# A change to a kernel

A Trainium2 kernel in Tile for eight cores. Each change is traced through the code before it is run; then its result is given, and at the end why.

## The kernel

This version passes the check below.

~~~python
import contextlib
import numpy as np
import concourse.bass as bass
import concourse.tile as tile
from concourse import mybir
from concourse.masks import make_identity
from concourse.libnrt import (
    PhysicalAddress,
    get_dma_mask_from_physical,
    logical_to_physical_core_id,
)
BF = mybir.dt.bfloat16
F16 = mybir.dt.float16
F32 = mybir.dt.float32
AF = mybir.ActivationFunctionType
OP = mybir.AluOpType
ET = mybir.EngineType
EPS = 1e-5
NT = 4
D = 512
KT = 4
E = 8
R = 8
def input_shard_spec():
    return {"L0_attn_X": ("core_a", ("core_b", "hbm"), None)}
def _tables():
    inv = 1.0 / 10000.0 ** (np.arange(0, 256, 2, dtype=np.float32) / np.float32(256))
    ang = (np.arange(2048, dtype=np.float32)[:, None] * inv[None, :]).astype(np.float32)
    cos, sin = np.cos(ang), np.sin(ang)
    ta = np.zeros((R, 128, 1040), np.float32)
    tb = np.zeros((R, 128, 2, 512), np.float32)
    for r in range(R):
        q = r % 4
        cs = np.stack([cos, sin], 1)[q * 512 : q * 512 + 512]
        ta[r, :, :1024] = cs.reshape(4, 128, 2, 128).transpose(1, 0, 2, 3).reshape(128, 1024)
        ta[r, :, 1032:1040] = np.arange(8)
        ta[r, :, 1024:1032] = (np.arange(8) // 4 == r // 4).astype(np.float32)
        tb[r] = cs.transpose(2, 1, 0)
    return ta.astype(np.float16), tb.astype(np.float16)
def kernel(tc: tile.TileContext, ins: dict, outs: list) -> None:
    nc = tc.nc
    V, S, P, G, SY = nc.vector, nc.scalar, nc.tensor, nc.gpsimd, nc.sync
    ta_np, tb_np = _tables()
    ta_d = nc.inline_tensor(ta_np, name="rope_tok")
    tb_d = nc.inline_tensor(tb_np, name="rope_col")
    out = outs[0][:].rearrange("b s d -> (b s) d")
    W_in, W_out = ins["L0_attn_W_in"], ins["L0_attn_W_out"]
    with contextlib.ExitStack() as st:
        cst = st.enter_context(tc.sbuf_pool(name="cst", bufs=1))
        wk = st.enter_context(tc.sbuf_pool(name="wk", bufs=4))
        ps = st.enter_context(tc.psum_pool(name="ps", bufs=6))
        ptp = st.enter_context(tc.psum_pool(name="ptp", bufs=1))
        psm = st.enter_context(tc.psum_pool(name="psm", bufs=1))
        dr = st.enter_context(tc.tile_pool(name="dr", bufs=1, space=bass.MemoryType.DRAM))
        def c(shape, dt, name):
            return cst.tile(shape, dt, name=name)
        gt = [c([128, R, D], BF, f"gt{t}") for t in range(NT)]
        recv = c([128, R, KT], F32, "recv")
        cc = st.enter_context(
            tc.collective(
                replica_groups=[list(range(8))],
                shared_outs=[recv[:]] + [g[:] for g in gt],
                sems=1 + NT,
            )
        )
        st.enter_context(tc.manual_schedule())
        x = c([128, NT, D], BF, "x")
        xv = ins["L0_attn_X"][0].rearrange("(t p) d -> p t d", p=128)
        rows = c([1, 5120], BF, "rows")
        LW, LB, BI, SB, B1 = 0, 512, 1024, 2560, 3072
        wkk = c([128, KT, 512], BF, "wkk")
        wvv = c([128, KT, 512], BF, "wvv")
        def wload(dst, lo, k0, k1):
            return dict(
                out=dst[:, k0:k1],
                in_=W_in[k0 * 128 : k1 * 128, lo : lo + 512].rearrange("(k p) c -> p k c", p=128),
            )
        SY.dma_start(out=x[:, 0], in_=xv[:, 0])
        S.dma_start(**wload(wkk, 512, 0, 2))
        SY.dma_start(out=x[:, 1], in_=xv[:, 1])
        S.dma_start(**wload(wkk, 512, 2, 4))
        SY.dma_start(out=x[:, 2:4], in_=xv[:, 2:4])
        SY.dma_start(**wload(wvv, 1024, 0, 4))
        pid = SY.partition_id()
        ta = c([128, 1040], F16, "ta")
        SY.dma_start(out=ta[:], in_=ta_d[bass.ds(pid, 1)].rearrange("o p f -> (o p) f"))
        wq = c([128, KT, 512], BF, "wq")
        SY.dma_start(out=wq[:], in_=W_in[:, 0:512].rearrange("(k p) c -> p k c", p=128))
        wo = c([128, KT, 512], BF, "wo")
        SY.dma_start(out=wo[:, 0:2], in_=W_out[0:256].rearrange("(f two) c -> f two c", two=2))
        SY.dma_start(out=rows[:, SB : SB + 512], in_=ins["L0_ffn_shared_b1"][:].unsqueeze(0))
        SY.dma_start(
            out=rows[:, B1 : B1 + 2048], in_=ins["L0_ffn_b1"][:].rearrange("e h -> (e h)").unsqueeze(0)
        )
        bo = c([1, 512], BF, "bo")
        SY.dma_start(out=bo[:], in_=ins["L0_attn_b_out"][:].unsqueeze(0))
        SY.dma_start(out=wo[:, 2:4], in_=W_out[256:512].rearrange("(k f) c -> f k c", k=2))
        tb = c([128, 2, 512], F16, "tb")
        SY.dma_start(out=tb[:], in_=tb_d[bass.ds(pid, 1)].rearrange("o p a f -> (o p) a f"))
        sw1 = c([128, KT, 512], BF, "sw1")
        SY.dma_start(out=sw1[:], in_=ins["L0_ffn_shared_w1"][:].rearrange("(k p) c -> p k c", p=128))
        gw = c([128, KT, E], BF, "gw")
        SY.dma_start(out=gw[:], in_=ins["L0_ffn_gate_w"][:].rearrange("(k p) e -> p k e", p=128))
        w1 = c([128, E, KT, 256], BF, "w1")
        w2 = c([128, E, 2, 512], BF, "w2")
        for e in range(0, E, 4):
            SY.dma_start(
                out=w1[:, e : e + 4].rearrange("p e k h -> p (e k) h"),
                in_=ins["L0_ffn_w1"][e : e + 4].rearrange("e (k p) h -> p (e k) h", p=128),
            )
        b2 = c([9, 512], BF, "b2")
        SY.dma_start(out=b2[0:8], in_=ins["L0_ffn_b2"][:])
        SY.dma_start(out=b2[8:9], in_=ins["L0_ffn_shared_b2"][:].unsqueeze(0))
        sw2 = c([128, KT, 512], BF, "sw2")
        SY.dma_start(out=sw2[:], in_=ins["L0_ffn_shared_w2"][:].rearrange("(k p) c -> p k c", p=128))
        for e in range(0, E, 4):
            SY.dma_start(
                out=w2[:, e : e + 4].rearrange("p e k h -> p (e k) h"),
                in_=ins["L0_ffn_w2"][e : e + 4].rearrange("e (k p) d -> p (e k) d", p=128),
            )
        idt = c([128, 128], F16, "idt")
        make_identity(nc, idt[:])
        ident = idt[:]
        G.dma_start(out=rows[:, LW : LW + 512], in_=ins["L0_attn_ln_w"][:].unsqueeze(0))
        G.dma_start(out=rows[:, LB : LB + 512], in_=ins["L0_attn_ln_b"][:].unsqueeze(0))
        G.dma_start(out=rows[:, BI : BI + 1536], in_=ins["L0_attn_b_in"][:].unsqueeze(0))
        ones = c([128, 512], F16, "ones")
        V.memset(ones[:], 1.0)
        mh = c([128, 8], F32, "mh")
        V.memset(mh[:], -0.5)
        epst = c([128, 1], F32, "epst")
        V.memset(epst[:], EPS)
        g9 = c([128, NT, 9], F16, "g9")
        V.memset(g9[:, :, 8:9], 1.0)
        warm = c([128, 1], F32, "warm")
        S.activation(warm[:], mh[:, 0:1], AF.Gelu)
        dum = psm.tile([128, 512], F32, tag="sm", name="dum")
        for _ in range(9):
            P.matmul(dum[:], ones[:, 0:128], ones[:], start=True, stop=True)
        tp2 = ptp.tile([128, 2, KT, 128], F16, tag="tp", name="tp2")
        def columns(name, specs):
            n = len(specs)
            cp = psm.tile([128, n], F32, tag="sm", name=name + "_ps")
            for i, ap in enumerate(specs):
                P.matmul(cp[:, i : i + 1], ap, ones[0:1, 0:1], start=True, stop=True)
            o = c([128, n], F32, name)
            V.tensor_copy(o[:], cp[:])
            return o
        def rcols(o, n):
            return [rows[:, o + i * 128 : o + i * 128 + 128] for i in range(n)]
        mv = c([128, NT, 2], F32, "mv")
        s0 = c([128, NT], F32, "s0")
        hT = c([128, KT, 512], F16, "hT")
        hhs, kps, vps, rin, vss, prs = {}, {}, {}, {}, {}, {}
        def stats(t):
            s6 = wk.tile([128, 6], F32, name="s6")
            V.bn_stats(s6[:], x[:, t])
            V.bn_aggr(mv[:, t], s6[:])
            ve = wk.tile([128, 1], F32, name="ve")
            V.tensor_scalar(ve[:], mv[:, t, 1:2], 1.0 + EPS, EPS * EPS, OP.mult, OP.add)
            G.tensor_tensor(s0[:, t : t + 1], ve[:], mh[:, 0:1], OP.pow)
        def norm(t):
            hh = wk.tile([128, D], F16, name="hh")
            V.tensor_scalar(hh[:], x[:, t], mv[:, t, 0:1], s0[:, t : t + 1], OP.subtract, OP.mult)
            hhs[t] = hh
        def trans(t):
            for k in range(KT):
                P.transpose(tp2[:, t % 2, k], hhs[t][:, k * 128 : k * 128 + 128], ident)
        def hcopy(t, ks, eng):
            for k in ks:
                o, i = hT[:, k, t * 128 : t * 128 + 128], tp2[:, t % 2, k]
                if eng is V:
                    V.tensor_scalar(o, i, vt[:, k : k + 1], vt[:, 4 + k : 5 + k], OP.mult, OP.add)
                else:
                    S.activation(o, i, AF.Identity, bias=vt[:, 4 + k : 5 + k], scale=vt[:, k : k + 1])
        def kvmm(dst, w, off, t):
            dst[t] = ps.tile([128, 512], F32, tag="mm", name="kvp")
            for k in range(KT):
                P.matmul(dst[t][:], hT[:, k, t * 128 : t * 128 + 128], w[:, k], start=k == 0, stop=False)
            P.matmul(dst[t][:], ones[0:1, 0:128], rows[:, BI + off : BI + off + 512], start=False, stop=True)
        def kmm(t):
            kvmm(kps, wkk, 512, t)
        def vmm(t):
            kvmm(vps, wvv, 1024, t)
        def knorm(t):
            junk = wk.tile([128, 512], F16, name="junk")
            n2 = wk.tile([128, 1], F32, name="n2")
            S.activation(junk[:], kps[t][:], AF.Square, accum_out=n2[:])
            rin[t] = wk.tile([128, 1], F32, name="ri")
            G.tensor_tensor(rin[t][:], n2[:], mh[:, 0:1], OP.pow)
        def vscale(t):
            vss[t] = wk.tile([128, 512], F16, name="vs")
            S.activation(vss[t][:], vps[t][:], AF.Copy, scale=rin[t][:])
        def prods(t):
            kp, vs = kps[t], vss[t]
            ke = kp[:, 0:256].rearrange("p (f two) -> p two f", two=2)
            vve = vs[:, 0:256].rearrange("p (f two) -> p two f", two=2)
            pr = wk.tile([128, 3, 2, 128], F16, name="pr")
            V.tensor_tensor(pr[:, 0], ke, vve, OP.mult)
            V.scalar_tensor_tensor(pr[:, 1, 0], ke[:, 1], -1.0, vve[:, 0], OP.mult, OP.mult)
            V.tensor_tensor(pr[:, 1, 1], ke[:, 0], vve[:, 1], OP.mult)
            tt = ta[:, t * 256 : t * 256 + 256].rearrange("p (a f) -> p a f", a=2)
            V.tensor_tensor(
                pr[:, 0:2], pr[:, 0:2], tt.unsqueeze(2).to_broadcast([128, 2, 2, 128]), OP.mult
            )
            V.tensor_tensor(
                pr[:, 2], kp[:, 256:512].rearrange("p (a f) -> p a f", a=2),
                vs[:, 256:512].rearrange("p (a f) -> p a f", a=2), OP.mult,
            )
            prs[t] = pr
        def asum(t):
            pr = prs[t]
            for k in range(KT):
                o = ap_[:, k, t : t + 1]
                if k < 2:
                    P.matmul(o, pr[:, 0, k], ones[:, 0:1], start=True, stop=False)
                    P.matmul(o, pr[:, 1, k], ones[:, 0:1], start=False, stop=True)
                else:
                    P.matmul(o, pr[:, 2, k - 2], ones[:, 0:1], start=True, stop=True)
        us = {}
        def resid(t):
            us[t] = wk.tile([128, D], F16, name="u")
            V.tensor_scalar(us[t][:], x[:, t], mv[:, t, 0:1], r1[:, t : t + 1], OP.subtract, OP.mult)
        nwm = c([128, KT + 1], F32, "nwm")
        def wmean(k):
            junk = wk.tile([128, 512], F16, name="junk")
            S.activation(junk[:], wo[:, k], AF.Copy, scale=-1.0 / D, accum_out=nwm[:, k : k + 1])
        stats(0)
        stats(1)
        norm(0)
        vt = columns("vt", rcols(LW, 4) + rcols(LB, 4))
        trans(0)
        hcopy(0, (0, 1), V)
        hcopy(0, (2, 3), S)
        norm(1)
        kmm(0)
        trans(1)
        hcopy(1, (0, 1), V)
        hcopy(1, (2, 3), S)
        stats(2)
        stats(3)
        kmm(1)
        knorm(0)
        norm(2)
        vmm(0)
        trans(2)
        knorm(1)
        hcopy(2, (0, 1), V)
        hcopy(2, (2, 3), S)
        norm(3)
        vmm(1)
        trans(3)
        vscale(0)
        hcopy(3, (0, 1), V)
        hcopy(3, (2, 3), S)
        kmm(2)
        vscale(1)
        prods(0)
        knorm(2)
        vmm(2)
        vt2 = columns(
            "vt2",
            [rows[:, BI + k : BI + 256 : 2] for k in range(2)]
            + rcols(BI + 256, 2)
            + rcols(SB, 4)
            + rcols(B1, 16),
        )
        wmean(0)
        prods(1)
        kmm(3)
        wmean(1)
        vscale(2)
        vmm(3)
        ap_ = psm.tile([128, KT, NT], F32, tag="sm", name="ap_")
        asum(0)
        asum(1)
        knorm(3)
        prods(2)
        wmean(2)
        r1 = c([128, NT], F32, "r1")
        v1 = c([128, NT], F32, "v1")
        nmb = c([128, NT], F32, "nmb")
        V.tensor_scalar(v1[:], mv[:, :, 1], EPS, None, OP.add)
        G.tensor_tensor(r1[:], v1[:], mh[:, 0:NT], OP.pow)
        V.tensor_scalar(nmb[:], mv[:, :, 0], -(D**-0.5), None, OP.mult)
        vscale(3)
        prods(3)
        qb = c([128, 2, 512], F16, "qb")
        qT = c([128, KT, 512], F16, "qT")
        asb = c([128, KT], F32, "asb")
        def qmm(k):
            qp = ps.tile([128, 512], F32, tag="mm", name="qp")
            for dk in range(KT):
                if k < 2:
                    w = wq[:, dk, 0:256].rearrange("p (f two) -> p two f", two=2)[:, k]
                else:
                    w = wq[:, dk, k * 128 : k * 128 + 128]
                P.matmul(qp[:], w, hT[:, dk], start=dk == 0, stop=dk == KT - 1)
            o = qb[:, k] if k < 2 else qT[:, k]
            S.activation(o, qp[:], AF.Identity, bias=vt2[:, k : k + 1])
        cosT, sinT = tb[:, 0], tb[:, 1]
        q1, q2, q3, q4 = (c([128, 512], F16, f"q{i}") for i in range(4))
        qmm(0)
        asum(2)
        qmm(1)
        resid(0)
        asum(3)
        V.tensor_reduce(asb[:], ap_[:], mybir.AxisListType.X, OP.add)
        inc = cc.remote_dma_broadcast_einops(
            recv[:], asb[:], remote_sem=cc.sems[0], repeat="R p f -> S p R f"
        )
        qmm(2)
        V.tensor_tensor(q1[:], qb[:, 0], cosT, OP.mult)
        V.tensor_tensor(q4[:], qb[:, 0], sinT, OP.mult)
        V.tensor_tensor(q2[:], qb[:, 1], sinT, OP.mult)
        V.tensor_tensor(q3[:], qb[:, 1], cosT, OP.mult)
        qmm(3)
        V.tensor_tensor(qT[:, 0], q1[:], q2[:], OP.subtract)
        V.tensor_tensor(qT[:, 1], q3[:], q4[:], OP.add)
        wmean(3)
        junk = wk.tile([128, 512], F16, name="junk")
        S.activation(junk[0:1], bo[:], AF.Copy, scale=-1.0 / D, accum_out=nwm[0:1, KT : KT + 1])
        boc = c([1, 512], F16, "boc")
        V.tensor_scalar(boc[:], bo[:], nwm[0:1, KT : KT + 1], None, OP.add)
        yp = {}
        def ypre(t):
            yp[t] = ps.tile([128, 512], F32, tag="mm", name="y")
            P.matmul(yp[t][:], ident, us[t][:], start=True, stop=False)
            P.matmul(yp[t][:], ones[0:1, 0:128], boc[:], start=False, stop=False)
        resid(1)
        ypre(0)
        ypre(1)
        iota = c([128, 8], F32, "iota")
        V.tensor_copy(iota[:], ta[:, 1032:1040])
        mask = c([128, 8], F32, "mask")
        V.tensor_copy(mask[:], ta[:, 1024:1032])
        cc.wait_inc(cc.sems[0], inc, acquire=[recv[:]])
        am = c([128, R, KT], F32, "am")
        V.tensor_tensor(am[:], recv[:], mask[:].unsqueeze(2).to_broadcast([128, R, KT]), OP.mult)
        acol = c([128, 2 * KT], F32, "acol")
        V.tensor_reduce(
            acol[:, 0:KT], am[:].rearrange("p r k -> p k r"), mybir.AxisListType.X, OP.add
        )
        V.tensor_tensor(acol[:, KT:], acol[:, 0:KT], nwm[:, 0:KT], OP.mult)
        wg = c([128, KT, 512], F16, "wg")
        for k in range(KT):
            a, b = acol[:, k : k + 1], acol[:, KT + k : KT + k + 1]
            if k % 2 == 0:
                V.tensor_scalar(wg[:, k], wo[:, k], nwm[:, k : k + 1], a, OP.add, OP.mult)
            else:
                S.activation(wg[:, k], wo[:, k], AF.Identity, scale=a, bias=b)
        resid(2)
        resid(3)
        x1 = c([128, NT, D], F16, "x1")
        zT = c([128, KT, 512], F16, "zT")
        gT = c([9, 512], F16, "gT")
        hs = c([128, 4, 512], F16, "hs")
        RD = D**-0.5
        vv = c([128, NT, 4], F32, "vv")
        zs, hps = {}, {}
        def ymm(t):
            for k in range(KT):
                P.matmul(
                    yp[t][:], qT[:, k, t * 128 : t * 128 + 128], wg[:, k], start=False, stop=k == KT - 1
                )
        def rstd(o, i):
            V.tensor_scalar(i, i, EPS, None, OP.add)
            G.tensor_tensor(o, i, mh[:, 0:1], OP.pow)
        def yvar(t):
            junk = wk.tile([128, 512], F16, name="junk")
            S.activation(junk[:], yp[t][:], AF.Square, scale=RD, accum_out=vv[:, t, 0:1])
            rstd(vv[:, t, 1:2], vv[:, t, 0:1])
        def mkx1(t):
            V.scalar_tensor_tensor(x1[:, t], yp[t][:], vv[:, t, 1:2], x[:, t], OP.mult, OP.add)
        def xvar(t):
            junk = wk.tile([128, 512], F16, name="junk")
            S.activation(
                junk[:], x1[:, t], AF.Square, scale=RD, bias=nmb[:, t : t + 1], accum_out=vv[:, t, 2:3]
            )
            rstd(vv[:, t, 3:4], vv[:, t, 2:3])
        def mkz(t):
            zs[t] = wk.tile([128, D], F16, name="z")
            V.tensor_scalar(zs[t][:], x1[:, t], mv[:, t, 0:1], vv[:, t, 3:4], OP.subtract, OP.mult)
        def ztrans(t):
            for k in range(KT):
                P.transpose(tp2[:, t % 2, k], zs[t][:, k * 128 : k * 128 + 128], ident)
            V.tensor_copy(zT[:, :, t * 128 : t * 128 + 128], tp2[:, t % 2])
        def shared(t):
            ts = slice(t * 128, t * 128 + 128)
            hp = ps.tile([128, 4, 128], F32, tag="mm", name="hp")
            for j in range(4):
                for k in range(KT):
                    P.matmul(
                        hp[:, j], sw1[:, k, j * 128 : j * 128 + 128], zT[:, k, ts],
                        start=k == 0, stop=k == KT - 1,
                    )
            for k in range(KT):
                P.matmul(lg[:, t], zT[:, k, ts], gw[:, k], start=k == 0, stop=k == KT - 1)
            hps[t] = hp
        def sgelu(t):
            for j in range(4):
                S.activation(
                    hs[:, j, t * 128 : t * 128 + 128], hps[t][:, j], AF.Gelu, bias=vt2[:, 4 + j : 5 + j]
                )
        ymm(0)
        yvar(0)
        ymm(1)
        yvar(1)
        ypre(2)
        ymm(2)
        ypre(3)
        ymm(3)
        lg = psm.tile([128, NT, E], F32, tag="sm", name="lg")
        mkx1(0)
        xvar(0)
        yvar(2)
        mkx1(1)
        xvar(1)
        mkz(0)
        yvar(3)
        ztrans(0)
        shared(0)
        mkx1(2)
        xvar(2)
        mkz(1)
        ztrans(1)
        shared(1)
        mkx1(3)
        xvar(3)
        mkz(2)
        ztrans(2)
        shared(2)
        sgelu(0)
        mkz(3)
        ztrans(3)
        shared(3)
        sgelu(1)
        sgelu(2)
        sgelu(3)
        def routing():
            ls = c([128, NT, E], F32, "ls")
            V.tensor_copy(ls[:], lg[:])
            m8 = c([128, NT, 8], F32, "m8")
            i8 = c([128, NT, 8], mybir.dt.uint32, "i8")
            for t in range(NT):
                V.max(m8[:, t], ls[:, t])
            for t in range(NT):
                V.max_index(i8[:, t], m8[:, t], ls[:, t])
            fi = c([128, NT, 2], F32, "fi")
            V.tensor_copy(fi[:], i8[:, :, 0:2])
            dd = c([128, 2, NT], F32, "dd")
            V.tensor_tensor(dd[:, 0], m8[:, :, 0], m8[:, :, 1], OP.subtract)
            S.activation(dd[:, 1], dd[:, 0], AF.Tanh, scale=0.5)
            pp = c([128, NT, 2], F32, "pp")
            V.tensor_scalar(pp[:, :, 0], dd[:, 1], 0.5, 0.5, OP.mult, OP.add)
            V.tensor_scalar(pp[:, :, 1], dd[:, 1], -0.5, 0.5, OP.mult, OP.add)
            gg = c([128, 2, NT, E], F32, "gg")
            sh = [128, NT, E]
            for i in range(2):
                V.tensor_tensor(
                    gg[:, i],
                    iota[:].unsqueeze(1).to_broadcast(sh),
                    fi[:, :, i : i + 1].to_broadcast(sh),
                    OP.is_equal,
                )
                V.tensor_tensor(gg[:, i], gg[:, i], pp[:, :, i : i + 1].to_broadcast(sh), OP.mult)
            V.tensor_tensor(g9[:, :, 0:8], gg[:, 0], gg[:, 1], OP.add)
        he = c([128, E, 2, 512], F16, "he")
        gsc = dr.tile([8, 512], F16, name="gsc")
        gb = c([128, E, 512], F16, "gb")
        for e in range(E):
            for j in range(2):
                hp = ps.tile([128, 512], F32, tag="mm", name="hp")
                for k in range(KT):
                    P.matmul(
                        hp[:], w1[:, e, k, j * 128 : j * 128 + 128], zT[:, k], start=k == 0, stop=k == KT - 1
                    )
                col = 8 + 2 * e + j
                S.activation(he[:, e, j], hp[:], AF.Gelu, bias=vt2[:, col : col + 1])
            if e == 0:
                routing()
            if e == 1:
                gp = ptp.tile([9, 512], F16, tag="tp", name="gp")
                for t in range(NT):
                    P.transpose(gp[:, t * 128 : t * 128 + 128], g9[:, t], ident)
                V.tensor_copy(gT[:], gp[:])
                SY.dma_start(out=gsc[:], in_=gT[0:8])
                SY.dma_start(out=gb[:], in_=gsc[:].unsqueeze(0).to_broadcast([128, 8, 512]))
        for e in range(E):
            V.tensor_tensor(
                he[:, e], he[:, e], gb[:, e].unsqueeze(1).to_broadcast([128, 2, 512]), OP.mult
            )
        ot = []
        for t in range(NT):
            ts = slice(t * 128, t * 128 + 128)
            f = ps.tile([128, 512], F32, tag="mm", name="f")
            P.matmul(f[:], gT[:, ts], b2[:], start=True, stop=False)
            for j in range(4):
                P.matmul(f[:], hs[:, j, ts], sw2[:, j], start=False, stop=False)
            for e in range(E):
                for j in range(2):
                    P.matmul(
                        f[:], he[:, e, j, ts], w2[:, e, j], start=False, stop=e == E - 1 and j == 1
                    )
            s6 = wk.tile([128, 6], F32, name="s6")
            m2 = wk.tile([128, 2], F32, name="m2")
            ve = wk.tile([128, 3], F32, name="vef")
            V.bn_stats(s6[:], f[:])
            V.bn_aggr(m2[:], s6[:])
            S.activation(ve[:, 0:1], m2[:, 1:2], AF.Sqrt, bias=epst[:])
            V.reciprocal(ve[:, 1:2], ve[:, 0:1])
            V.scalar_tensor_tensor(ve[:, 2:3], m2[:, 0:1], -1.0, ve[:, 1:2], OP.mult, OP.mult)
            tt = wk.tile([128, D], F16, name="tt")
            S.activation(tt[:], f[:], AF.Identity, bias=ve[:, 2:3], scale=ve[:, 1:2])
            o = c([128, D], BF, f"o{t}")
            V.tensor_tensor(o[:], tt[:], x1[:, t], OP.add)
            ot.append(o)
        ov = out.rearrange("(r t p) d -> t p r d", r=R, t=NT)
        phys = {n: [logical_to_physical_core_id(lg, n, trn_type="TRN2") for lg in range(128)] for n in (0, 1)}
        def mask_to0(node, lg):
            base = lg - lg % 8
            return phys[node][base], get_dma_mask_from_physical(phys[node][lg], phys[node][base])
        total = {
            n: sum(bin(mask_to0(n, r)[1]).count("1") for r in range(1, 8)) for n in (0, 1)
        }
        for arm in tc.SwitchCoreId([ET.Pool, ET.SP], n=256):
            lg = arm.logical
            node = arm.node_id_4 & 1
            if lg % 8 == 0:
                cc.wait_entry_barrier(synchronizes=[])
                for t in range(NT):
                    SY.dma_start(out=ov[t, :, 0], in_=ot[t][:])
                    cc.wait_inc(cc.sems[1 + t], total[node], acquire=[gt[t][:]])
                    SY.dma_start(out=ov[t, :, 1:8], in_=gt[t][:, 1:8])
            else:
                dst, m = mask_to0(node, lg)
                pa = PhysicalAddress.from_phys(dst)
                for t in range(NT):
                    cc.remote_dma(
                        gt[t][:, lg % 8],
                        ot[t][:],
                        remote_sem=cc.sems[1 + t],
                        pid=pa.pnc,
                        routing_id=pa.rid,
                        dma_engine_mask=m,
                    )
~~~

## The check

Each version is built for the chip and then run in the instruction-level simulator with its race detector on. The run must end, and the outputs must be finite and agree with the reference within bounds. A version can fail by a data race, a semaphore race, a deadlock, NaN or inf, wrong values, a read of memory that it has not written, or a refusal by the build. The simulator fills memory that was never written with NaN and refuses most reads of bytes that still belong to an earlier tile. Tile gives a tile its slot at its first write; tiles of one tag take their slots in the order in which the code first writes them, while other ready work may be reordered; a deadlock over slots is found when the kernel is built. The race detector takes semaphore waits and drains, with what follows from them, as order. Queue order serves between TensorE's matmuls and transposes, except in the row-tile case below; on another engine it does not order a compute instruction's write after an earlier compute instruction's read, whatever the distance. It also counts as data races, when nothing orders them, two engines on one PSUM bank and 32-partition quadrant, reads included; two matmuls from different row tiles of one tiling mode into one bank and quadrant; and two Pool instructions in which different Q7 cores both read or both write the same 16 partitions, the cores being counted from each operand's start partition. A wait on an engine's compute instruction covers its earlier compute instructions. Most reads of SBUF or PSUM bytes last written under another tensor's name are refused, padding included.

## Change 1, to the kernel above

~~~diff
--- before.py
+++ after.py
@@ -48,7 +48,7 @@
     with contextlib.ExitStack() as st:
         cst = st.enter_context(tc.sbuf_pool(name="cst", bufs=1))
         wk = st.enter_context(tc.sbuf_pool(name="wk", bufs=4))
-        ps = st.enter_context(tc.psum_pool(name="ps", bufs=6))
+        ps = st.enter_context(tc.psum_pool(name="ps", bufs=5))
         ptp = st.enter_context(tc.psum_pool(name="ptp", bufs=1))
         psm = st.enter_context(tc.psum_pool(name="psm", bufs=1))
         dr = st.enter_context(tc.tile_pool(name="dr", bufs=1, space=bass.MemoryType.DRAM))
@@ -76,6 +76,8 @@
                 in_=W_in[k0 * 128 : k1 * 128, lo : lo + 512].rearrange("(k p) c -> p k c", p=128),
             )
         SY.dma_start(out=x[:, 0], in_=xv[:, 0])
+        S.dma_start(out=rows[:, LW : LW + 512], in_=ins["L0_attn_ln_w"][:].unsqueeze(0))
+        S.dma_start(out=rows[:, LB : LB + 512], in_=ins["L0_attn_ln_b"][:].unsqueeze(0))
         S.dma_start(**wload(wkk, 512, 0, 2))
         SY.dma_start(out=x[:, 1], in_=xv[:, 1])
         S.dma_start(**wload(wkk, 512, 2, 4))
@@ -121,8 +123,6 @@
         idt = c([128, 128], F16, "idt")
         make_identity(nc, idt[:])
         ident = idt[:]
-        G.dma_start(out=rows[:, LW : LW + 512], in_=ins["L0_attn_ln_w"][:].unsqueeze(0))
-        G.dma_start(out=rows[:, LB : LB + 512], in_=ins["L0_attn_ln_b"][:].unsqueeze(0))
         G.dma_start(out=rows[:, BI : BI + 1536], in_=ins["L0_attn_b_in"][:].unsqueeze(0))
         ones = c([128, 512], F16, "ones")
         V.memset(ones[:], 1.0)
@@ -137,7 +137,10 @@
         dum = psm.tile([128, 512], F32, tag="sm", name="dum")
         for _ in range(9):
             P.matmul(dum[:], ones[:, 0:128], ones[:], start=True, stop=True)
-        tp2 = ptp.tile([128, 2, KT, 128], F16, tag="tp", name="tp2")
+        tpa = ptp.tile([128, 4, 2, 128], F16, tag="tpa", name="tpa")
+        tpb = ptp.tile([128, 4, 2, 128], F16, tag="tpb", name="tpb")
+        def tps(t, k):
+            return (tpa if k < 2 else tpb)[:, t, k % 2]
         def columns(name, specs):
             n = len(specs)
             cp = psm.tile([128, n], F32, tag="sm", name=name + "_ps")
@@ -165,10 +168,10 @@
             hhs[t] = hh
         def trans(t):
             for k in range(KT):
-                P.transpose(tp2[:, t % 2, k], hhs[t][:, k * 128 : k * 128 + 128], ident)
+                P.transpose(tps(t, k), hhs[t][:, k * 128 : k * 128 + 128], ident)
         def hcopy(t, ks, eng):
             for k in ks:
-                o, i = hT[:, k, t * 128 : t * 128 + 128], tp2[:, t % 2, k]
+                o, i = hT[:, k, t * 128 : t * 128 + 128], tps(t, k)
                 if eng is V:
                     V.tensor_scalar(o, i, vt[:, k : k + 1], vt[:, 4 + k : 5 + k], OP.mult, OP.add)
                 else:
@@ -220,44 +223,52 @@
         us = {}
         def resid(t):
             us[t] = wk.tile([128, D], F16, name="u")
-            V.tensor_scalar(us[t][:], x[:, t], mv[:, t, 0:1], r1[:, t : t + 1], OP.subtract, OP.mult)
+            G.tensor_scalar(us[t][:], x[:, t], mv[:, t, 0:1], r1[:, t : t + 1], OP.subtract, OP.mult)
         nwm = c([128, KT + 1], F32, "nwm")
         def wmean(k):
             junk = wk.tile([128, 512], F16, name="junk")
             S.activation(junk[:], wo[:, k], AF.Copy, scale=-1.0 / D, accum_out=nwm[:, k : k + 1])
+        def hc(t):
+            hcopy(t, (0, 1), V)
+            hcopy(t, (2, 3), S)
+        r1 = c([128, NT], F32, "r1")
+        v1 = c([128, NT], F32, "v1")
+        nmb = c([128, NT], F32, "nmb")
         stats(0)
         stats(1)
         norm(0)
         vt = columns("vt", rcols(LW, 4) + rcols(LB, 4))
         trans(0)
-        hcopy(0, (0, 1), V)
-        hcopy(0, (2, 3), S)
+        hc(0)
         norm(1)
+        trans(1)
         kmm(0)
-        trans(1)
-        hcopy(1, (0, 1), V)
-        hcopy(1, (2, 3), S)
+        hc(1)
         stats(2)
         stats(3)
         kmm(1)
         knorm(0)
         norm(2)
+        trans(2)
+        hc(2)
         vmm(0)
-        trans(2)
         knorm(1)
-        hcopy(2, (0, 1), V)
-        hcopy(2, (2, 3), S)
         norm(3)
+        trans(3)
+        hc(3)
         vmm(1)
-        trans(3)
+        V.tensor_scalar(v1[:], mv[:, :, 1], EPS, None, OP.add)
+        G.tensor_tensor(r1[:], v1[:], mh[:, 0:NT], OP.pow)
+        V.tensor_scalar(nmb[:], mv[:, :, 0], -(D**-0.5), None, OP.mult)
         vscale(0)
-        hcopy(3, (0, 1), V)
-        hcopy(3, (2, 3), S)
+        prods(0)
+        resid(0)
         kmm(2)
         vscale(1)
-        prods(0)
         knorm(2)
-        vmm(2)
+        wmean(0)
+        prods(1)
+        resid(1)
         vt2 = columns(
             "vt2",
             [rows[:, BI + k : BI + 256 : 2] for k in range(2)]
@@ -265,24 +276,20 @@
             + rcols(SB, 4)
             + rcols(B1, 16),
         )
-        wmean(0)
-        prods(1)
+        vmm(2)
+        ap_ = psm.tile([128, KT, NT], F32, tag="sm", name="ap_")
+        wmean(1)
         kmm(3)
-        wmean(1)
+        asum(0)
         vscale(2)
-        vmm(3)
-        ap_ = psm.tile([128, KT, NT], F32, tag="sm", name="ap_")
-        asum(0)
-        asum(1)
         knorm(3)
         prods(2)
+        resid(2)
+        vmm(3)
+        asum(1)
         wmean(2)
-        r1 = c([128, NT], F32, "r1")
-        v1 = c([128, NT], F32, "v1")
-        nmb = c([128, NT], F32, "nmb")
-        V.tensor_scalar(v1[:], mv[:, :, 1], EPS, None, OP.add)
-        G.tensor_tensor(r1[:], v1[:], mh[:, 0:NT], OP.pow)
-        V.tensor_scalar(nmb[:], mv[:, :, 0], -(D**-0.5), None, OP.mult)
+        wmean(3)
+        resid(3)
         vscale(3)
         prods(3)
         qb = c([128, 2, 512], F16, "qb")
@@ -301,39 +308,36 @@
         cosT, sinT = tb[:, 0], tb[:, 1]
         q1, q2, q3, q4 = (c([128, 512], F16, f"q{i}") for i in range(4))
         qmm(0)
+        junk = wk.tile([128, 512], F16, name="junk")
+        S.activation(junk[0:1], bo[:], AF.Copy, scale=-1.0 / D, accum_out=nwm[0:1, KT : KT + 1])
         asum(2)
+        boc = c([1, 512], F16, "boc")
+        V.tensor_scalar(boc[:], bo[:], nwm[0:1, KT : KT + 1], None, OP.add)
+        iota = c([128, 8], F32, "iota")
+        V.tensor_copy(iota[:], ta[:, 1032:1040])
+        mask = c([128, 8], F32, "mask")
+        V.tensor_copy(mask[:], ta[:, 1024:1032])
+        V.tensor_tensor(q1[:], qb[:, 0], cosT, OP.mult)
+        V.tensor_tensor(q4[:], qb[:, 0], sinT, OP.mult)
         qmm(1)
-        resid(0)
+        qmm(2)
         asum(3)
         V.tensor_reduce(asb[:], ap_[:], mybir.AxisListType.X, OP.add)
         inc = cc.remote_dma_broadcast_einops(
             recv[:], asb[:], remote_sem=cc.sems[0], repeat="R p f -> S p R f"
         )
-        qmm(2)
-        V.tensor_tensor(q1[:], qb[:, 0], cosT, OP.mult)
-        V.tensor_tensor(q4[:], qb[:, 0], sinT, OP.mult)
+        qmm(3)
         V.tensor_tensor(q2[:], qb[:, 1], sinT, OP.mult)
         V.tensor_tensor(q3[:], qb[:, 1], cosT, OP.mult)
-        qmm(3)
         V.tensor_tensor(qT[:, 0], q1[:], q2[:], OP.subtract)
         V.tensor_tensor(qT[:, 1], q3[:], q4[:], OP.add)
-        wmean(3)
-        junk = wk.tile([128, 512], F16, name="junk")
-        S.activation(junk[0:1], bo[:], AF.Copy, scale=-1.0 / D, accum_out=nwm[0:1, KT : KT + 1])
-        boc = c([1, 512], F16, "boc")
-        V.tensor_scalar(boc[:], bo[:], nwm[0:1, KT : KT + 1], None, OP.add)
         yp = {}
         def ypre(t):
             yp[t] = ps.tile([128, 512], F32, tag="mm", name="y")
             P.matmul(yp[t][:], ident, us[t][:], start=True, stop=False)
             P.matmul(yp[t][:], ones[0:1, 0:128], boc[:], start=False, stop=False)
-        resid(1)
         ypre(0)
         ypre(1)
-        iota = c([128, 8], F32, "iota")
-        V.tensor_copy(iota[:], ta[:, 1032:1040])
-        mask = c([128, 8], F32, "mask")
-        V.tensor_copy(mask[:], ta[:, 1024:1032])
         cc.wait_inc(cc.sems[0], inc, acquire=[recv[:]])
         am = c([128, R, KT], F32, "am")
         V.tensor_tensor(am[:], recv[:], mask[:].unsqueeze(2).to_broadcast([128, R, KT]), OP.mult)
@@ -345,12 +349,10 @@
         wg = c([128, KT, 512], F16, "wg")
         for k in range(KT):
             a, b = acol[:, k : k + 1], acol[:, KT + k : KT + k + 1]
-            if k % 2 == 0:
+            if k != 3:
                 V.tensor_scalar(wg[:, k], wo[:, k], nwm[:, k : k + 1], a, OP.add, OP.mult)
             else:
                 S.activation(wg[:, k], wo[:, k], AF.Identity, scale=a, bias=b)
-        resid(2)
-        resid(3)
         x1 = c([128, NT, D], F16, "x1")
         zT = c([128, KT, 512], F16, "zT")
         gT = c([9, 512], F16, "gT")
@@ -364,8 +366,7 @@
                     yp[t][:], qT[:, k, t * 128 : t * 128 + 128], wg[:, k], start=False, stop=k == KT - 1
                 )
         def rstd(o, i):
-            V.tensor_scalar(i, i, EPS, None, OP.add)
-            G.tensor_tensor(o, i, mh[:, 0:1], OP.pow)
+            G.scalar_tensor_tensor(o, i, EPS, mh[:, 0:1], OP.add, OP.pow)
         def yvar(t):
             junk = wk.tile([128, 512], F16, name="junk")
             S.activation(junk[:], yp[t][:], AF.Square, scale=RD, accum_out=vv[:, t, 0:1])
@@ -383,8 +384,11 @@
             V.tensor_scalar(zs[t][:], x1[:, t], mv[:, t, 0:1], vv[:, t, 3:4], OP.subtract, OP.mult)
         def ztrans(t):
             for k in range(KT):
-                P.transpose(tp2[:, t % 2, k], zs[t][:, k * 128 : k * 128 + 128], ident)
-            V.tensor_copy(zT[:, :, t * 128 : t * 128 + 128], tp2[:, t % 2])
+                P.transpose(tps(t, k), zs[t][:, k * 128 : k * 128 + 128], ident)
+        def zcopy(t):
+            ts = slice(t * 128, t * 128 + 128)
+            V.tensor_copy(zT[:, 0:2, ts], tpa[:, t])
+            S.copy(zT[:, 2:4, ts], tpb[:, t])
         def shared(t):
             ts = slice(t * 128, t * 128 + 128)
             hp = ps.tile([128, 4, 128], F32, tag="mm", name="hp")
@@ -416,23 +420,27 @@
         yvar(2)
         mkx1(1)
         xvar(1)
+        yvar(3)
         mkz(0)
-        yvar(3)
         ztrans(0)
+        mkx1(2)
+        zcopy(0)
         shared(0)
-        mkx1(2)
         xvar(2)
         mkz(1)
         ztrans(1)
+        mkx1(3)
+        zcopy(1)
         shared(1)
-        mkx1(3)
         xvar(3)
         mkz(2)
         ztrans(2)
+        zcopy(2)
+        sgelu(0)
         shared(2)
-        sgelu(0)
         mkz(3)
         ztrans(3)
+        zcopy(3)
         shared(3)
         sgelu(1)
         sgelu(2)
@@ -480,7 +488,7 @@
             if e == 0:
                 routing()
             if e == 1:
-                gp = ptp.tile([9, 512], F16, tag="tp", name="gp")
+                gp = ptp.tile([9, 512], F16, tag="tpa", name="gp")
                 for t in range(NT):
                     P.transpose(gp[:, t * 128 : t * 128 + 128], g9[:, t], ident)
                 V.tensor_copy(gT[:], gp[:])
~~~

### Trace

1. The hunks, in order.
 - `ps` goes from `bufs=6` to 5.
 - The `ln_w` and `ln_b` loads into `rows` move from the `G` queue to the `S` queue.
 - `tp2` (one bank, tag `tp`) becomes `tpa` and `tpb` (own tags), reached through `tps(t, k)`. `trans` and `hcopy` follow.
 - `resid` moves from V to G. `hc` is new, and `r1`, `v1` and `nmb` are set earlier.
 - The k/v/norm section is reordered, with `ap_`, `vt2`, `wmean` and `resid` moved.
 - The q section is reordered; the `boc`, `iota` and `mask` work is earlier.
 - `wg` k=1 goes from S to V; only k=3 stays on S.
 - `rstd` becomes one `G.scalar_tensor_tensor`.
 - `ztrans` loses its copy; `zcopy` splits it between V (`tpa`) and S (`tpb`). The tail order changes.
 - `gp` takes tag `tpa`.

2. PSUM space. `tpa` is 4·2·128 F16 = 2048 bytes, exactly one bank, and so is `tpb`. The sum is `ps` 5 + `ptp` 2 tags × 1 + `psm` 1 = 8 banks of 8. `gp` [9,512] F16 is 1024 bytes and fits the `tpa` slot. It fits with no bank spare.

3. Does tag `mm` with five slots deadlock? First writes in order: k0, k1, v0, v1, k2 fill slots 0 to 4.
 - The sixth, v2, needs a slot freed, for which k0 gone is enough. Its readers `knorm(0)` and `prods(0)` both stand before `vmm(2)`.
 - The seventh, k3, needs a second one gone, such as v0, whose reader `vscale(0)` is earlier.
 - The eighth, v3, needs a third one gone, such as k1 or v1: `prods(1)` and `vscale(1)` stand earlier.
 - q0 to q3 follow `vscale(3)` and `prods(3)`, so every k and v has all its readers written by then, and each q is read by its own activation.
 - y0 to y3 take four slots; hp0 takes the fifth, an old q slot.
 - hp1 needs y0: `mkx1(0)` is long before. hp2 and hp3 take y1 and y2, read by `mkx1(1)` and `mkx1(2)`. The first expert tile takes y3, read by `mkx1(3)` before `shared(1)`; the next takes hp0 after `sgelu(0)`.
 Every needed release precedes its allocation in code order, so no cycle forms.

4. Tag `sm`, one slot: `dum`, `vt_ps`, `vt2_ps`, `ap_`, `lg`. `ap_` is first written by `asum(0)`, after the `V.tensor_copy` inside `columns("vt2", ...)`. `lg` is first written in `shared(0)`, after `V.tensor_reduce(asb[:], ap_[:], ...)`. No interleaving of two owners arises.

5. `ap_` flags: could a `start=True` of one column destroy an open group? For k<2 the pair start/stop runs back to back before the next start, so no group is open when bits are cleared. The Trainium skill's PSUM page says a first matmul clears bits and not data, so finished columns stay. `lg` is written the same way, column block by block.

6. Bank conflicts on the transposes. `trans(1)` now stands after `hc(0)` and before `kmm(0)`. P writes `tpa[:, 1]` while V could still read `tpa[:, 0]`: same bank, different bytes. Is anything ordering them? The framework serialises any same-bank pair of two engines within one tensor, so P waits for V's `hcopy(0, (0, 1), V)` on `tpa` and for S on `tpb`. V only ever reads `tpa` and S only `tpb`, in `hcopy` and `zcopy` alike, so the two readers never share a bank. That is safer than the former shared `tp2`.

7. Transpose contents. `tps(t, k)` gives [128,128] at index t, k%2; the first (t=0,k=0), a middle (t=2,k=1 in `tpa`) and the last (t=3,k=3 in `tpb`) lie inside the tiles. `zcopy` moves [128,2,128] into `zT[:, 0:2, ts]` and `zT[:, 2:4, ts]`; shapes agree and both halves are written by `ztrans(t)`. `zcopy(t)` precedes `shared(t)` for all four t. The F16 runs are 128 even elements, so each lands whole.

8. `gp` in tag `tpa`: the last use of `tpa` is `zcopy(3)`, before e==1, so the slot is free. `gp` is fully written by four transposes before `V.tensor_copy(gT[:], gp[:])`.

9. `resid` on G. Operands are `x`, `mv`, `r1` and `us[t]`, all SBUF, so the ban on PSUM for GpSimd is not touched. `r1` comes from `G.tensor_tensor(r1[:], v1[:], ...)`. Would two Q7 cores meet on one partition group? Every operand starts at partition 0 with 128 rows, so each core touches only its own 16 partitions in both instructions; the read after write is a tracked dependency. `v1` reads all of `mv`, complete after `stats(3)`. Four `u` tiles fit four bufs; `ypre` reads follow all four `resid` calls.

10. `rstd`: `(i + EPS) ** -0.5` from `G.scalar_tensor_tensor(o, i, EPS, mh[:, 0:1], OP.add, OP.pow)`. The value equals the former pair, and no later line reads `i` with EPS added. `pow` as a tensor op already runs on G. Whether G accepts this two-op form is not stated by the Trainium skill; operands are F32 SBUF columns, and no printed line speaks against it. Some doubt about the build stays here.

11. The moved loads. The Trainium skill's DMA page ties casts to GpSimd, so a float32 `ln_w` on the S queue would be refused. Biases such as `L0_attn_b_out` and `L0_ffn_shared_b1` already load by `SY` into BF tiles without a cast, and `W_in` through S likewise, which suggests BF inputs throughout; the `ln_w` dtype itself is not printed. `rows` is created above and `columns("vt", ...)` reads it later.

12. Moved reads in the q and y parts. `q1` and `q4` need `qb[:, 0]` from `qmm(0)`, above them; `q2` and `q3` need `qb[:, 1]`, after `qmm(1)`. `boc` follows the activation writing `nwm[0:1, KT:KT+1]`. `wmean` 0 to 3 all precede `acol`. `asum(t)` always follows `prods(t)`. `vt2` precedes the first `qmm`.

13. Correction to step 1: with `k != 3`, k=1 alone moves to V, as k=0 and 2 were already there. `(wo + nwm)·a` equals `a·wo + a·nwm`, so values hold.

14. Tail: `mkx1(2)` follows `yvar(2)`, `mkx1(3)` follows `yvar(3)`, and `xvar(t)` precedes `mkz(t)` for t=0..3. `sgelu(0)` follows `shared(0)`. The remote sends, semaphore counts and waits are unchanged, and `asb` is still reduced after `asum(3)`.

15. Weighing: no fault was found. The riskiest new access is P writing the next block of `tpa` while V reads an earlier one, closed by the per-bank tracking in step 6; remaining doubt lies in the new G instruction and the HWDGE loads. The forecast is a pass.

Verdict before the run: it passes the check (chance of passing: 80 in 100).

### Result

The version was refused by the build.

~~~text
ValueError: I-519: Engine Pool is invalid for TensorScalarPtr instruction. Must be DVE. A scalar_tensor_tensor runs only on the Vector engine (DVE), and the compiler refuses the program. Use nc.vector.scalar_tensor_tensor
~~~

## Trying a fix

Message I-519 says that a scalar_tensor_tensor, lowered as TensorScalarPtr, may run only on DVE and was given to Pool. Step 10 left this open as a doubt. The only such call on `G` is in `rstd`: `G.scalar_tensor_tensor(o, i, EPS, mh[:, 0:1], OP.add, OP.pow)`, reached from `yvar` and `xvar`; the others, in `prods`, `mkx1` and the tail, are on `V`. Change 1 set it off by fusing the former add on V and pow on G. A repair can supply `i + EPS` and then the power in forms that Pool takes. The pow already ran as `G.tensor_tensor`, so adding with `G.tensor_scalar` before it keeps the whole of `rstd` on Pool, as the change intended; moving the fused call to V would put the pow there.

~~~diff
--- before.py
+++ after.py
@@ -367,5 +367,6 @@
                 )
         def rstd(o, i):
-            G.scalar_tensor_tensor(o, i, EPS, mh[:, 0:1], OP.add, OP.pow)
+            G.tensor_scalar(i, i, EPS, None, OP.add)
+            G.tensor_tensor(o, i, mh[:, 0:1], OP.pow)
         def yvar(t):
             junk = wk.tile([128, 512], F16, name="junk")
~~~

No scalar_tensor_tensor remains on Pool, and the two steps compute the same value in SBUF. Both start at partition 0, so each Q7 core keeps to its own 16 partitions, and Tile tracks the add before the pow. No space changes. The main risk is that the message names TensorScalarPtr: `resid` on `G` takes pointer scalars and could meet a similar refusal, though it is a plain tensor_scalar. A fault hidden behind the build error is also possible. Chance of passing: 80 in 100.

The patched version passed the check.

The run confirms that the build takes the separate add and pow on Pool, and `resid` on `G` as well, so the forecast's main risk did not occur; the patched version was not run on a chip. The patch cures the fault. It gives up only the fusion into one instruction and keeps both steps of `rstd` on Pool. Adding on V as before the change would be another way, which no run tested together with the rest of the change.

## Why change 1 failed

The deciding rule comes from the message: a `scalar_tensor_tensor` may be issued only on the Vector engine, whatever its operands and ALU operations are. Before the change `rstd` met it by never using that form: it added EPS with a Vector `tensor_scalar` and raised to the power with a Pool `tensor_tensor`. `yvar` and `xvar` call it for four values of t each, so the one line stands for eight such instructions; the message names the kind once.

On a chip. The build refuses this version, so no program exists and nothing reaches a chip.

The trace in hindsight. Step 10 went wrong. It asked whether G accepts "this two-op form" and then set only the earlier `pow`, the place and dtype of the operands and "no printed line speaks against it" against the question, leaving "Some doubt about the build". That `pow` already ran on G in `tensor_tensor` shows nothing about another instruction.

The code before the change gave a hint: every `scalar_tensor_tensor` there, in `prods`, `mkx1` and the output loop, is issued on V, and `rstd` used two instructions on two engines. The hint is no proof; the engine rule itself stands in the message.

Step 9 is weak in the same way. It settles memory and cores for `G.tensor_scalar` in `resid` but not whether that form is legal on Pool; the patched version leaves `resid` on G and passed.

Step 6 overstates only in calling the split "safer": V and S do share a bank in the old `tp2`, yet the same tracking ordered them. Step 13 calls itself a correction but corrects nothing, since step 1 already said that k=1 moves and that only k=3 stays on S. Step 15 ranked the `tpa` access as the riskiest and the G instruction only as a remaining doubt, and forecast a pass.

To carry over. When a change gives an engine an instruction that it did not run before, by a move or by fusing two into one, check that this instruction kind is allowed on that engine, apart from its operands and ALU operations; `scalar_tensor_tensor` belongs on the Vector engine only.
